# A change to a kernel

A Trainium2 kernel in Tile. Each change is traced through the code before it is run; then its result is given, and at the end why.

## The inputs

From the reference program:

~~~python
kernel_name = 'mk_xattn_ffn_d2_seqx_r4_23f0f0'
~~~

The reference program's inputs, by name, type and shape:

~~~text
x: float32 [2, 1024, 256]
ctx_1024: float32 [2, 64, 256]
L0_xattn_Wq: float32 [256, 512]
L0_xattn_Wk: float32 [256, 512]
L0_xattn_Wv: float32 [256, 512]
L0_xattn_Wo: float32 [512, 256]
L0_xattn_bo: float32 [256]
L0_ffn_W1: float32 [8, 1024, 256]
L0_ffn_b1: float32 [8, 1024]
L0_ffn_W2: float32 [8, 256, 1024]
L0_ffn_b2: float32 [8, 256]
L1_xattn_Wq: float32 [256, 256]
L1_xattn_Wk: float32 [256, 256]
L1_xattn_Wv: float32 [256, 256]
L1_xattn_Wo: float32 [256, 256]
L1_ffn_gamma_x: float32 [256]
L1_ffn_gamma_slot: float32 [256]
L1_ffn_slot_embeds: float32 [8, 128, 256]
L1_ffn_w1: float32 [256, 1024]
L1_ffn_w2: float32 [1024, 256]
~~~

## The kernel

This version passes the check below. Parts that the changes do not touch are left out, as marked.

~~~python
from contextlib import ExitStack
import concourse.bass as bass
import concourse.tile as tile
from concourse import mybir
from concourse.bass import ds, ts
from concourse.masks import make_identity
from concourse._compat import with_exitstack
FP = mybir.dt.float32
AF = mybir.ActivationFunctionType
ALU = mybir.AluOpType
AX = mybir.AxisListType
PSUM = bass.MemoryType.PSUM
P = 128
B = 2
S = 1024
D = 256
DC = D // P
NK = 64
QT = 4
QN = QT * P
NQ = B * S // QN
LN_EPS = 1e-5
RMS_EPS = 1e-12
BIG = 3.4028234e38
H0, DH0, WIN, KJ = 8, 64, 4, 16
C0 = H0 * DH0 // P
NBW = B * WIN
NG, FF = 8, 1024
OC = FF // P
GN = B * S // NG
H1, DH1 = 16, 16
C1 = H1 * DH1 // P
NPR = 4
NSLOT = 1024
EC = NSLOT // P
ST = S // P
XW = D + 2
SQ = 32
R4 = P // SQ
@with_exitstack
def tile_kernel(
# ... lines 42 to 55 left out
    w1_in: bass.AP,
    slots_in: bass.AP,
    m12_in: bass.AP,
    out: bass.AP,
):
    nc = tc.nc
    const = ctx.enter_context(tc.tile_pool(name="const", bufs=1))
    stat = ctx.enter_context(tc.tile_pool(name="stat", bufs=4))
    ps = [
        ctx.enter_context(tc.tile_pool(name=f"ps_{i}", bufs=4, space=PSUM)) for i in range(2)
    ]
    def bank(name, side=0):
        return ps[side].tile([P, 512], FP, tag="bank", name=name)
    ident = const.tile([P, P], FP, name="ident")
    make_identity(nc, ident)
    ones = const.tile([P, P], FP, name="ones")
    nc.gpsimd.memset(ones, 1.0)
    zero = const.tile([P, 1], FP, name="zero")
    nc.gpsimd.memset(zero, 0.0)
    p_half = const.tile([P, QT], FP, name="p_half")
    nc.gpsimd.memset(p_half, 0.5)
    m_half = const.tile([P, QT], FP, name="m_half")
    nc.gpsimd.memset(m_half, -0.5)
    xq = [const.tile([P, QT, D], FP, name=f"x{q}") for q in range(NQ)]
    gx = const.tile([P, DC], FP, name="gx")
    parity = const.tile([P, 2], FP, name="parity")
    nc.vector.tensor_reduce(
        parity,
        ident.rearrange("p (hp e d) -> p e hp d", e=2, d=DH1),
        AX.XY,
        ALU.add,
    )
    seT = const.tile([P, 2, DC, 512], FP, tag="seT", name="seT")
    def moments(xt, name):
        st = stat.tile([P, QT, 6], FP, tag="bn" + name[0], name=f"bn_{name}")
        mv = stat.tile([P, QT, 2], FP, tag="mv" + name[0], name=f"mv_{name}")
        for t in range(QT):
            nc.vector.bn_stats(st[:, t, :], xt[:, t, :])
            nc.vector.bn_aggr(mv[:, t, :], st[:, t, :])
        rstd = stat.tile([P, QT], FP, tag="rstd" + name[0], name=f"rstd_{name}")
        nc.gpsimd.tensor_scalar(rstd, mv[:, :, 1], LN_EPS, None, ALU.add)
        nc.gpsimd.tensor_tensor(rstd, rstd, m_half, ALU.pow)
        return mv, rstd
    def transposed(src, dst, name, side=0):
        for c in range(DC):
            pt = bank(f"pt_{name}_{c}", side)
            for t in range(QT):
                nc.tensor.transpose(pt[:, ts(t, P)], src[:, t, ts(c, P)], ident)
            nc.any.tensor_copy(dst[:, c, :], pt)
    def turned(src, dst, tr, late=False):
        for t in range(QT):
            turn = nc.vector.transpose(
                tr[:, :, :, t, :].rearrange("p r c n -> p c r n"),
                src[:, t, 0:D].rearrange("p (c r n) -> p c r n", c=DC, r=R4),
            )
            if late:
                tc.keep_in_program_order(turn)
        to = dst.rearrange("p c (t i n) -> p (c t) i n", t=QT, i=R4)
        for i in range(R4):
            for r in range(R4):
                nc.sync.dma_start(
                    out=to[ts(r, SQ), :, i, :],
                    in_=tr[ts(i, SQ), r].rearrange("p c t n -> p (c t) n"),
                )
    outr = out.rearrange("(q t p) d -> q p t d", t=QT, p=P)
    QB = NQ // B
    keep, pools = {}, {}
    def open_pool(name, **kw):
        pools[name] = ctx.enter_context(
            tc.tile_pool(name=name, bufs=1, reuse_waits="tile", **kw)
        )
        return pools[name]
    def open_keep(b):
        keep[b] = open_pool(f"keep_{b}", side=("left", "right")[b])
    xhs, xhTs = {}, {}
    lgs = [[None] * ST for _ in range(B)]
    ecs = {}
    rmaxs, zcs, mTs, mbs = {}, {}, {}, {}
    def copy(engine, dst, src):
        if engine == 0:
            nc.scalar.copy(dst, src)
        else:
            nc.vector.tensor_copy(dst, src)
    stats = {}
    def token_stats(q):
        mv, rstd = moments(xq[q], f"m_{q}")
        f = stat.tile([P, QT], FP, tag="f", name=f"f_{q}")
        nc.gpsimd.tensor_tensor(f, mv[:, :, 1], p_half, ALU.pow)
        stats[q] = mv, rstd, f
    def norm_tokens(q):
        if q not in stats:
            token_stats(q)
        mv, rstd, f = stats[q]
        tc.keep_in_program_order(
            nc.vector.tensor_scalar(f, f, float(D) ** 0.5, None, ALU.mult)
        )
        nc.vector.tensor_tensor(f, f, rstd, ALU.mult)
        nc.vector.tensor_scalar(f, f, RMS_EPS, None, ALU.max)
        nc.vector.reciprocal(f, f)
        nc.vector.tensor_tensor(f, f, rstd, ALU.mult)
        nc.vector.tensor_scalar(f, f, float(D) ** 0.5, None, ALU.mult)
        xh = keep[q // QB].tile([P, QT, XW], FP, tag=f"xh_{q % QB}", name=f"xh_{q}")
        nc.gpsimd.memset(xh[:, :, D:XW], 1.0)
        for t in range(QT):
            nc.vector.tensor_scalar(
                xh[:, t, 0:D], xq[q][:, t, :], mv[:, t, 0:1], f[:, t : t + 1],
                ALU.subtract, ALU.mult,
            )
        xhs[q] = xh
    def turn_tokens(q):
        xhT = pools["mw"].tile([P, DC, QN], FP, tag="xhT", name=f"xhT_{q}", bufs=3)
        tr = pools["mw"].tile([P, R4, DC, QT, SQ], FP, tag="tr", name=f"tr_m_{q}", bufs=2)
        turned(xhs[q], xhT, tr)
        xhTs[q] = xhT
    def logits(b, s):
        q, t = b * QB + s // QT, s % QT
        if s == 0:
            zcs[b] = stat.tile([P, ST], FP, tag="zc", name=f"zc_{b}")
            rmaxs[b] = pools["md"].tile([P, NSLOT], FP, tag="rmax", name=f"rmax_{b}")
        lg = keep[b].tile([P, NSLOT], FP, tag=f"lg_{s}", name=f"lg_{b}_{s}")
        lgs[b][s] = lg
        nm = stat.tile([P, 2], FP, tag="nm", name=f"nm_{b}_{s}")
        for n in range(NSLOT // 512):
            pl = bank(f"pl_{b}_{s}_{n}", 0)
            for dc in range(DC):
                nc.tensor.matmul(
                    pl,
                    lhsT=xhTs[q][:, dc, ts(t, P)],
                    rhs=seT[:, n, dc, :],
                    start=(dc == 0),
                    stop=(dc == DC - 1),
                )
            nc.vector.tensor_tensor_reduce(
                lg[:, ts(n, 512)], pl, zero.to_broadcast([P, 512]), -1.0,
                BIG if n == 0 else nm[:, 0:1], ALU.add, ALU.min, nm[:, n : n + 1],
            )
            rm = rmaxs[b][:, ts(n, 512)]
            if s == 1:
                nc.vector.scalar_tensor_tensor(
                    rm, lgs[b][0][:, ts(n, 512)], -1.0, pl, ALU.mult, ALU.max
                )
            elif s > 1:
                nc.vector.tensor_tensor(rm, rm, pl, ALU.max)
        if t == 0:
            ecs[q] = keep[b].tile([P, 2, QT, 512], FP, tag=f"ec_{q % QB}", name=f"ec_{q}")
        nc.scalar.activation(
            ecs[q][:, :, t, :],
            lg.rearrange("p (h n) -> p h n", h=2),
            AF.Exp,
            bias=nm[:, 1:2],
            scale=-1.0,
            accum_out=zcs[b][:, s : s + 1],
        )
    trs = {}
    def turn(q, h, late=False):
        if q < QB:
            tr = pools["m12"].tile(
                [P, R4, EC // 2, QT, SQ], FP, tag="tr", name=f"tr_{q}_{h}", bufs=2
            )
        else:
            if h == 0:
                trs[q] = keep[0].tile(
                    [P, 2, R4, EC // 2, QT, SQ], FP, tag=f"ec_{q % QB}", name=f"tr_{q}"
                )
            tr = trs[q][:, h]
        half = ecs[q][:, h]
        for t in range(QT):
            ins = nc.vector.transpose(
                tr[:, :, :, t, :].rearrange("p r c n -> p c r n"),
                half[:, t, :].rearrange("p (c r n) -> p c r n", c=EC // 2, r=R4),
            )
            if late:
                tc.keep_in_program_order(ins)
        to = half.rearrange("p a b -> p (a b)").rearrange("p (k i n) -> p k i n", i=R4, n=SQ)
        for i in range(R4):
            for r in range(R4):
                nc.sync.dma_start(
                    out=to[ts(r, SQ), :, i, :],
                    in_=tr[ts(i, SQ), r].rearrange("p c t n -> p (c t) n"),
                )
    def largest(b):
        mT = stat.tile([P, EC], FP, tag="mT", name=f"mT_{b}")
        for h in range(EC // 4):
            pm = bank(f"pm_{b}_{h}", 1)
            for c in range(4):
                nc.tensor.transpose(pm[:, ts(c, P)], rmaxs[b][:, ts(4 * h + c, P)], ident)
            nc.vector.tensor_reduce(
                mT[:, ts(h, 4)], pm.rearrange("p (c n) -> p c n", c=4), AX.X, ALU.max
            )
        dg = pools["mw"].tile([P, EC, P], FP, tag="dg", name=f"dg_{b}")
        nc.vector.tensor_tensor(
            dg,
            ident.unsqueeze(1).to_broadcast([P, EC, P]),
            mT.unsqueeze(2).to_broadcast([P, EC, P]),
            ALU.mult,
        )
        mTs[b] = dg
    def spread(b):
        dgf = mTs[b].rearrange("p c n -> p (c n)")
        mb = pools["md"].tile([P, NSLOT], FP, tag="mb", name=f"mb_{b}")
        for n in range(NSLOT // 512):
            pb = bank(f"pb_{b}_{n}", 1)
            nc.tensor.matmul(pb, lhsT=ones, rhs=dgf[:, ts(n, 512)], start=True, stop=True)
            copy(n, mb[:, ts(n, 512)], pb)
        mbs[b] = mb
    def less(b, s):
        nc.gpsimd.tensor_tensor(lgs[b][s], lgs[b][s], mbs[b], ALU.add)
    def dispatch(b, s):
        nc.scalar.activation(lgs[b][s], lgs[b][s], AF.Exp, scale=-1.0)
    slTs, prs, pts, sls, hss, m12s = {}, {}, {}, {}, {}, []
    def gather(b, c):
        pz = bank(f"psl_{b}_{c}", 0)
        for s in range(ST):
            nc.tensor.matmul(
                pz[:, 0:XW],
                lhsT=lgs[b][s][:, ts(c, P)],
                rhs=xhs[b * QB + s // QT][:, s % QT, :],
                start=(s == 0),
                stop=(s == ST - 1),
            )
        rz = stat.tile([P, 1], FP, tag="rz", name=f"rz_{b}_{c}")
        nc.vector.reciprocal(rz, pz[:, D : D + 1])
        sl = pools["m12"].tile([P, D], FP, tag="sl", name=f"sl_{b}_{c}", bufs=2)
        nc.vector.tensor_scalar(sl, pz[:, 0:D], rz, None, ALU.mult)
        sls[c] = sl
    def turn_slots(b, c):
        if c % 2 == 0:
            pts[c // 2] = bank(f"pst_{b}_{c // 2}", 1)
        pt = pts[c // 2]
        for dc in range(DC):
            nc.tensor.transpose(
                pt[:, ds(dc * 2 * P + (c % 2) * P, P)], sls[c][:, ts(dc, P)], ident
            )
        if c % 2 and c < EC - 1:
            for dc in range(DC):
                slots_out(b, c // 2, dc)
    def slots_out(b, c2, dc):
        nc.vector.tensor_scalar(
            slTs[b][:, dc, ts(c2, 2 * P)], pts[c2][:, ts(dc, 2 * P)], gx[:, dc : dc + 1],
            None, ALU.mult,
        )
    lefts, rights = [], {}
    def sum_weights():
        m1s = m12s[0]
        a11, a12 = m1s[:, 0, 0:512], m1s[:, 1, 0:512]
        a21, a22 = m1s[:, 0, 512:], m1s[:, 1, 512:]
        st = const.tile([P, DC, NSLOT], FP, tag="seT", name="m1_sums")
        s1, s2, s4 = st[:, 0, 0:512], st[:, 0, 512:], st[:, 1, 0:512]
        nc.gpsimd.tensor_tensor(s1, a21, a22, ALU.add)
        nc.gpsimd.tensor_tensor(a21, a11, a21, ALU.subtract)
        nc.gpsimd.tensor_tensor(s2, s1, a11, ALU.subtract)
        nc.gpsimd.tensor_tensor(s4, a12, s2, ALU.subtract)
        lefts.extend([a11, a12, s4, a22, s1, s2, a21])
    def sum_slots(b):
        x = slTs[b]
        b11, b12, b21, b22 = x[:, 0, 0:512], x[:, 0, 512:], x[:, 1, 0:512], x[:, 1, 512:]
        t0, t1_ = (
            keep[b].tile([P, QT, XW], FP, tag=f"xh_{i}", name=f"sl_sums_{b}_{i}").rearrange(
# ... lines 314 to 317 left out
        t1, t2, t4 = t0[:, 0:512], t0[:, 512:1024], t1_[:, 0:512]
        slots_out(b, EC // 2 - 1, 0)
        nc.vector.tensor_tensor(t1, b12, b11, ALU.subtract)
        slots_out(b, EC // 2 - 1, 1)
        nc.vector.tensor_tensor(t2, b22, t1, ALU.subtract)
        nc.vector.tensor_tensor(b12, b22, b12, ALU.subtract)
        nc.vector.tensor_tensor(t4, b21, t2, ALU.subtract)
        rights[b] = [b11, b21, b22, t4, t1, t2, b12]
    def hidden(b):
        def alone(i, j):
            to = bank(f"pmh_{b}_{j}_{i}", nb[0] % 2)
            nb[0] += 1
            nc.tensor.matmul(
                to,
                lhsT=lefts[i][:, ts(j, P)],
                rhs=slTs[b][:, i, 0:512] if i < 2 else rights[b][i],
                start=True,
                stop=True,
            )
            return to
        def gelu(h):
            nc.scalar.activation(h, h, AF.Gelu)
        NU = OC // 2
        p1s = [alone(0, 0)]
        turn_slots(b, EC - 1)
        p1s.append(alone(0, 1))
        p2 = alone(1, 0)
        sum_slots(b)
        hs = {}
        def begin(j):
            for g in range(2):
                for u in range(2):
                    fc = j + u * NU
                    if fc % 2 == 0:
                        hss[b, g, fc // 2] = keep[b].tile(
                            [P, 2, 512], FP, tag=f"lg_{4 * g + fc // 2}", name=f"mh_{b}_{g}_{fc}"
                        )
            hs[j] = [
                hss[b, g, (j + u * NU) // 2][:, j % 2, :] for g in range(2) for u in range(2)
            ]
            nc.scalar.copy(hs[j][0], p1s[j])
# ... lines 359 to 384 left out
    def next_bank(name):
        nb[0] += 1
        return bank(name, nb[0] % 2)
    def rows(to, left, right, m, steps=range(QT)):
        for k in steps:
            nc.tensor.matmul(
                to,
                lhsT=left(k, m),
                rhs=right[:, k, :],
                start=(k == 0),
                stop=(k == QT - 1),
            )
    ADD, SUB = ALU.add, ALU.subtract
    def tt(dst, x, y, op):
        nc.vector.tensor_tensor(dst, x, y, op)
    def sums(dst, x, y, op):
        for i in range(2):
            tt(dst[i], x[i], y[i], op)
    def by_tile(t):
        return t.rearrange("p (k d) -> p k d", k=QT)
    def sum_rights(m, t1, t2, t4, late=False):
        (b11, b12), (b21, b22) = m
        first = nc.vector.tensor_tensor(t1, b12, b11, SUB)
        if late:
            tc.keep_in_program_order(first)
        tt(t2, b22, t1, SUB)
        tt(t4, b21, t2, SUB)
        tt(b12, b22, b12, SUB)
    m2t = []
    def processed(b):
        m2s = m12s[1]
        right = [[m2s[:, ts(u, QT), ts(d, P)] for d in range(2)] for u in range(2)]
        if b == 0:
            t0, t1_ = (
                keep[0].tile([P, QT, XW], FP, tag=f"xh_{i}", name=f"m2_sums_{i}").rearrange(
# ... lines 420 to 426 left out
        for g in range(2):
            prs[b, g] = pools["md"].tile(
                [P, EC // 2, D], FP, tag=("rmax", "mb")[g], name=f"pr_{b}_{g}"
            )
            pr.append([prs[b, g][:, :, ts(d, P)] for d in range(2)])
# ... lines 432 to 434 left out
        def of(a):
            return lambda k, m: a[k // 2][:, k % 2, ts(m, P)]
        def prod(i, a, w):
            to = next_bank(f"pp_{b}_{i}")
            for m in range(QT):
                rows(to[:, ts(m, P)], of(a), w, m)
            return to
        p2, p1 = next_bank(f"pp_{b}_2"), next_bank(f"pp_{b}_1")
        w2, w1 = right[1][0], right[0][0]
# ... lines 444 to 451 left out
        if b == 0:
            sum_rights(right, t1, t2, t4, True)
            turn(1, 1)
        else:
# ... lines 456 to 475 left out
    def pieces(b):
        def halved(q, h):
            e = ecs[q][:, h].rearrange("p t n -> p (t n)")
            return e[:, 0:NSLOT], e[:, NSLOT:]
        def spare(i, name):
            return [
                keep[0].tile([P, NSLOT], FP, tag=f"lg_{i + j}", name=f"{name}_{j}")
                for j in range(2)
            ]
# ... lines 485 to 491 left out
    def first_sums(b):
        a11, _, a21, a22, s3 = lefts_c[b][:5]
        sums(s3, a11, a21, SUB)
        sums(a21, a21, a22, ADD)
    def combined(b):
        def kept(i, name):
            return keep[b].tile([P, 2, 512], FP, tag=f"lg_{i}", name=f"{name}_{b}")
# ... lines 499 to 505 left out
        def of(a):
            v = [i.rearrange("p (c t n) -> p c t n", c=2, t=QT) for i in a]
            return lambda k, m: v[k // 2][:, k % 2, m, :]
        def prod(i, a, w):
            to = next_bank(f"pc_{b}_{i}")
            for m in range(QT):
                rows(to[:, ts(m, P)], of(a), w, m)
            return by_tile(to)
        def add(g, d, src):
            for t in range(QT):
                add_tile(g, d, t, src[:, t, :])
        def add_tile(g, d, t, src):
            s = g * QT + t
            xt = xq[b * QB + g][:, t, :].rearrange("p (d n) -> p d n", d=2)[:, d, :]
            nc.vector.scalar_tensor_tensor(
                xt,
                src.unsqueeze(1).to_broadcast([P, d.stop - d.start, P]),
                zcs[b][:, s : s + 1],
                xt,
                ALU.mult,
                ALU.add,
            )
        def store(g, t):
            nc.sync.dma_start(
                out=outr[b * QB + g][:, t, :], in_=xq[b * QB + g][:, t, :]
            )
        lo, hi, both = slice(0, 1), slice(1, 2), slice(0, 2)
# ... lines 533 to 546 left out
        add(1, lo, p4)
        p7 = prod(7, s3, right[0][1])
        tt(u3, u3, p7, ADD)
        if b == 0:
            sums(s4, a12, s2, SUB)
        p6 = prod(6, s2, t2)
        tt(u3, u3, p6, ADD)
        add(1, both, u3)
        add(0, hi, p6)
        p5 = prod(5, a21, t1)
        add(1, hi, p5)
        for t in range(QT):
            store(1, t)
        add(0, hi, p5)
        for t in range(QT):
            p3 = next_bank(f"pc_{b}_3_{t}")[:, 0:P]
            rows(p3, of(s4), right[1][1], t)
            add_tile(0, hi, t, p3)
            store(0, t)
    with (
        tc.tile_pool(name="w1p", bufs=1, side="right") as w1p,
        tc.tile_pool(name="ln", bufs=2, side="right") as lnp,
    ):
        w1s = w1p.tile([P, 4, DC, D], FP, name="w1s")
        wk1s, wv1s, wq1s, wo1s = (w1s[:, i] for i in range(4))
        se = w1p.tile([P, EC, D], FP, name="se")
        ggb = w1p.tile([P, 2, D], FP, name="ggb")
        NCT, NPE = DC * 2 * B * NK, DC * NK
        fr = w1p.tile([P, NCT + NPE + NG * OC], FP, name="fr")
        ctxd = fr[:, 0:NCT].rearrange("p (c b e s) -> p c b e s", c=DC, b=B, e=2)
        pes = fr[:, NCT : NCT + NPE].rearrange("p (c s) -> p c s", c=DC)
        b1s = fr[:, NCT + NPE :].rearrange("p (g c) -> p g c", g=NG)
        def layernorm(xt, name, side=0):
            mv, rstd = moments(xt, name)
            hn = lnp.tile([P, QT, D], FP, tag="hn", name=f"hn_{name}")
            for t in range(QT):
                nc.vector.tensor_scalar(
                    hn[:, t, :], xt[:, t, :], mv[:, t, 0:1], rstd[:, t : t + 1],
                    ALU.subtract, ALU.mult,
                )
            hT = lnp.tile([P, DC, QN], FP, tag="hT", name=f"hT_{name}")
            transposed(hn, hT, name, side)
            return hT
        wide = ExitStack()
        wff = wide.enter_context(tc.tile_pool(name="wff", bufs=3))
        ffc = wide.enter_context(tc.tile_pool(name="ffc", bufs=1))
        weights = {}
        def load_group(g, parts=(OC,)):
            wg = wff.tile([P, OC, 2, D], FP, tag="wg", name=f"wg_{g}")
            i = 0
            for n in parts:
                nc.sync.dma_start(out=wg[:, i : i + n], in_=wff_in[g, :, i : i + n])
                i += n
            weights[g] = wg[:, :, 0, :], wg[:, :, 1, :]
        b2z = ffc.tile([P, NG, D], FP, name="b2z")
        bo_bc = ffc.tile([P, D], FP, name="bo_bc")
        mts, bss = [], []
        def product(g):
            if g not in weights:
                load_group(g)
            w1g, w2g = weights[g]
            pm = bank(f"pmt_{g}", 1)
            for oc in range(OC):
                for hc in range(DC):
                    nc.tensor.matmul(
                        pm[:, ts(hc, D)],
                        lhsT=w1g[:, oc, ts(hc, P)],
                        rhs=w2g[:, oc, :],
                        start=(oc == 0 and hc == 0),
                        stop=(oc == OC - 1 and hc == DC - 1),
                    )
            mt = ffc.tile([P, DC, D], FP, name=f"mt_{g}")
            nc.any.tensor_copy(mt, pm.rearrange("p (c n) -> p c n", c=DC))
            mts.append(mt)
        def bias_rows(g):
            acc = b2z[:, g, :]
            if g < 2:
                pp = bank(f"pp0_{g}", 1)
                for oc in range(OC):
                    j = oc % 4
                    nc.tensor.matmul(
                        pp[ds(32 * j, 32), 0:D],
                        lhsT=b1s[:, g, oc : oc + 1].to_broadcast([P, 32]),
                        rhs=weights[g][1][:, oc, :],
                        start=(oc < 4),
                        stop=(oc >= 4),
                    )
                nc.vector.scalar_tensor_tensor(
                    acc, pp[:, 0:D], 1.0 / 32.0, acc, ALU.mult, ALU.add
                )
                return
            for oc in range(OC):
                nc.vector.scalar_tensor_tensor(
                    acc, weights[g][1][:, oc, :], b1s[:, g, oc : oc + 1], acc, ALU.mult, ALU.add
                )
        def bias(g):
            pb = bank(f"pbs_{g}", 1)
            nc.tensor.matmul(pb[:, 0:D], lhsT=ones, rhs=b2z[:, g, :], start=True, stop=True)
            bs = ffc.tile([P, D], FP, name=f"bs_{g}")
            nc.any.tensor_copy(bs, pb[:, 0:D])
            bss.append(bs)
        hTfs = {}
        def norm_ff(q, side=0):
            hTfs[q] = layernorm(xq[q], f"f0_{q}", side)
        def feed_forward(q, side=0):
            for i in range(QN // GN):
                g = q * (QN // GN) + i
                xg = xq[q][:, ts(i, 2), :]
                nc.gpsimd.tensor_tensor(
                    xg, xg, bss[g].unsqueeze(1).to_broadcast([P, 2, D]), ALU.add
                )
                po = bank(f"po_{g}", side)
                for t in range(2):
                    for dc in range(DC):
# ... lines 661 to 670 left out
        def load_layer1():
            nc.sync.dma_start(out=w1s, in_=w1_in)
            nc.sync.dma_start(out=se, in_=slots_in)
            nc.sync.dma_start(out=gx, in_=gx_in)
            nc.sync.dma_start(out=ggb, in_=gammas.partition_broadcast(P))
        with tc.tile_pool(name="p0", bufs=1) as p0, tc.tile_pool(name="a0", bufs=2) as a0:
            wk0s = p0.tile([P, DC, H0 * DH0], FP, name="wk0s")
            wv0s = p0.tile([P, DC, H0 * DH0], FP, name="wv0s")
            wq0s = p0.tile([P, C0, D], FP, name="wq0s")
            wo0s = p0.tile([P, C0, D], FP, name="wo0s")
            xTs = {}
            def load_quad(q):
                xTs[q] = p0.tile([P, DC, QN], FP, tag="xT", name=f"xT{q}", bufs=3)
                nc.sync.dma_start(out=xTs[q], in_=xT[q])
                nc.sync.dma_start(out=xq[q], in_=x[q])
            nc.gpsimd.memset(b2z, 0.0)
            load_group(0, (1, 1, 2, 2, 2))
# ... lines 688 to 690 left out
            ):
                nc.sync.dma_start(out=t_, in_=s_)
            load_quad(0)
            load_group(1, (4, 4))
# ... lines 695 to 700 left out
            hcT = p0.tile([P, DC, B, NK], FP, name="hcT")
# ... lines 702 to 707 left out
            wqm = p0.tile([P, C0], FP, name="wqm")
# ... lines 709 to 714 left out
            kT = p0.tile([P, C0, P], FP, name="kT")
            vblk = p0.tile([P, C0, NBW, 2, KJ], FP, name="vblk")
# ... lines 717 to 748 left out
            wk = p0.tile([P, DC, NBW, H0 * KJ], FP, name="wk")
            for dc in range(DC):
                pws = [bank(f"pwk_{dc}_{e}") for e in range(2)]
                for c in range(C0):
                    for e in range(2):
                        r = slice(e * DH0, (e + 1) * DH0)
                        nc.tensor.matmul(
                            pws[e][:, ts(c, P)],
                            lhsT=wq0s[r, c, ts(dc, P)],
                            rhs=kT[r, c, :],
                            start=True,
                            stop=True,
                        )
                wkv = wk[:, dc].rearrange("p w (c e j) -> p e c w j", e=2, c=C0)
# ... lines 763 to 766 left out
            vw = p0.tile([P, NBW, D], FP, name="vw")
            for g in range(NBW // 2):
                pw = bank(f"pvw_{g}")
                for i in range(2):
                    for c in range(C0):
                        nc.tensor.matmul(
                            pw[ds(32 * c, 32), ts(i, D)],
                            lhsT=vblk[:, c, 2 * g + i].rearrange("p e j -> p (e j)"),
                            rhs=wo0s[:, c, :],
                            start=True,
                            stop=True,
                        )
                nc.vector.tensor_tensor(
# ... lines 780 to 785 left out
            def weigh(q):
                _, rstd = moments(xq[q], f"a0_{q}")
                psc = bank(f"psc_{q}")
                for t in range(QT):
# ... lines 790 to 797 left out
                NGR = QT * H0
                pscv = psc.rearrange("p (g j) -> p g j", j=KJ)
                mx = stat.tile([P, NGR], FP, tag="mx", name=f"mx_{q}")
                nc.vector.tensor_reduce(mx, pscv, AX.X, ALU.max)
                e_t = a0.tile([P, NGR, KJ], FP, tag="e_t", name=f"e_{q}")
# ... lines 803 to 808 left out
                sm = stat.tile([P, NGR], FP, tag="sm", name=f"sm_{q}")
                nc.vector.tensor_reduce(sm, e_t, AX.X, ALU.add)
                nc.vector.reciprocal(sm, sm)
                at = a0.tile([P, NGR, KJ], FP, tag="at", name=f"at_{q}")
# ... lines 813 to 816 left out
            def attend(q):
# ... lines 818 to 821 left out
                atT = a0.tile([P, QN], FP, tag="atT", name=f"atT_{q}")
                nc.scalar.copy(atT, pat)
                for i in range(2):
                    po = bank(f"po0_{q}_{i}")
                    for k in range(2):
                        t = 2 * i + k
                        nc.tensor.matmul(
                            po[:, ts(k, D)],
                            lhsT=atT[:, ts(t, P)],
                            rhs=vw[:, (q * QT + t) // 2, :],
                            start=True,
                            stop=True,
                        )
                    xi = xq[q][:, ts(i, 2), :]
                    nc.vector.tensor_tensor(
                        xi, xi, po.rearrange("p (t d) -> p t d", t=2), ALU.add
# ... lines 838 to 868 left out
        norm_ff(2)
        bias(5)
        bias_rows(6)
        feed_forward(2)
        bias(6)
        with (
            tc.tile_pool(name="a1c", bufs=1, side="right") as a1c,
            tc.tile_pool(name="a1", bufs=2, side="right") as a1,
        ):
            sn = a1c.tile([P, EC], FP, name="sn")
            gg = ggb[:, 0, :]
            def slot_norms():
                sq = a1c.tile([P, D], FP, name="sq")
                p_half8 = a1c.tile([P, EC], FP, name="p_half8")
                nc.gpsimd.memset(p_half8, 0.5)
                for c in range(EC):
                    nc.scalar.activation(
                        sq, se[:, c, :], AF.Square, accum_out=sn[:, c : c + 1]
                    )
                nc.gpsimd.tensor_tensor(sn, sn, p_half8, ALU.pow)
                nc.vector.tensor_scalar(sn, sn, RMS_EPS, None, ALU.max)
                nc.vector.reciprocal(sn, sn)
                nc.vector.tensor_scalar(sn, sn, float(D) ** 0.5, None, ALU.mult)
                nc.vector.tensor_tensor(gg, gg, ggb[:, 1, :], ALU.mult)
            def turn_slot_rows(h):
                for c in range(h * QT, (h + 1) * QT):
                    tc.keep_in_program_order(
                        nc.vector.scalar_tensor_tensor(
                            se[:, c, :], se[:, c, :], sn[:, c : c + 1], gg, ALU.mult, ALU.mult
                        )
                    )
                tr = lnp.tile([P, R4, DC, QT, SQ], FP, tag="tr", name=f"tr_se_{h}")
                turned(se[:, ts(h, QT), :], seT[:, h], tr, late=True)
            kblk = a1c.tile([P, C1, B, 2, NK], FP, name="kblk")
            pk = bank("pk1", 1)
            for c in range(C1):
                for dc in range(DC):
                    nc.tensor.matmul(
                        pk[:, ts(c, P)],
                        lhsT=wk1s[:, dc, ts(c, P)],
                        rhs=ctxd[:, dc, :, 0, :],
                        start=(dc == 0),
                        stop=(dc == DC - 1),
                    )
            for c in range(C1):
                for e in range(2):
                    nc.scalar.activation(
                        kblk[:, c, :, e, :],
                        pk[:, ts(c, P)].rearrange("p (b s) -> p b s", b=B),
                        AF.Copy,
                        scale=parity[:, e : e + 1],
                    )
            vblk1 = a1c.tile([P, B, H1 // 2, 2, DH1], FP, name="vblk1")
            nc.gpsimd.memset(vblk1, 0.0)
            pv = bank("pv1", 1)
            for b in range(B):
                for dc in range(DC):
                    nc.tensor.matmul(
                        pv[:, ts(b, D)],
                        lhsT=ctxd[:, dc, b].rearrange("p e s -> p (e s)"),
                        rhs=wv1s[:, dc, :],
                        start=(dc == 0),
                        stop=(dc == DC - 1),
                    )
            pvv = pv.rearrange("p (b r e d) -> p b r e d", b=B, e=2, d=DH1)
            for e in range(2):
                r = slice(e * NK, (e + 1) * NK)
                nc.scalar.copy(vblk1[r, :, :, e, :], pvv[r, :, :, e, :])
            hTs, qTs, oTs = {}, {}, {}
            def queries(q):
                qTs[q] = a1.tile([P, C1, QN], FP, tag="qT", name=f"qT_{q}")
                for c in range(C1):
                    pq = bank(f"pq_{q}_{c}", 1)
                    for dc in range(DC):
                        nc.tensor.matmul(
                            pq,
                            lhsT=wq1s[:, dc, ts(c, P)],
                            rhs=hTs[q][:, dc, :],
                            start=(dc == 0),
                            stop=(dc == DC - 1),
                        )
                    nc.any.tensor_copy(qTs[q][:, c, :], pq)
            def output(q, halves=(0, 1)):
                for i in halves:
                    pf = bank(f"pf_{q}_{i}", 1)
                    for k in range(2):
                        for c in range(C1):
                            nc.tensor.matmul(
                                pf[:, ts(k, D)],
                                lhsT=oTs[q][:, c, ts(2 * i + k, P)],
                                rhs=wo1s[:, c, :],
                                start=(c == 0),
                                stop=(c == C1 - 1),
                            )
                    xi = xq[q][:, ts(i, 2), :]
                    nc.vector.tensor_tensor(
                        xi, xi, pf.rearrange("p (t d) -> p t d", t=2), ALU.add
                    )
            slot_norms()
            hTs[0] = layernorm(xq[0], "a1_0", 1)
            product(7)
            norm_ff(NQ - 1)
            turn_slot_rows(0)
            bias_rows(7)
            vsum = a1c.tile([P, C1, B], FP, name="vsum")
            pvs = bank("pvs", 1)
            for c in range(C1):
                for b in range(B):
                    nc.tensor.matmul(
                        pvs[:, 2 * (c * B + b) : 2 * (c * B + b) + 2],
                        lhsT=vblk1[:, b, ts(c, NPR)].rearrange("p r e d -> p (r e d)"),
                        rhs=ones[:, 0:2],
                        start=True,
                        stop=True,
                    )
            nc.vector.tensor_scalar(
                vsum,
                pvs[:, 0 : 2 * C1 * B].rearrange("p (c b k) -> p c b k", c=C1, k=2)[:, :, :, 0],
                0.5,
                None,
                ALU.mult,
            )
            queries(0)
            bias(7)
            work = ExitStack()
            for q in range(NQ):
                b = q * QN // S
                oTs[q] = a1.tile([P, C1, QN], FP, tag="oT", name=f"oT_{q}")
                for c in range(C1):
                    if c == 1 and q == 0:
                        turn_slot_rows(1)
                    if c == 0 and q > 1:
                        norm_tokens(q - 2)
                        turn_tokens(q - 2)
                    psgs = [bank(f"psg_{q}_{c}_{j}") for j in range(NPR)]
                    for j in range(NPR):
                        r = ds(32 * j, 32)
                        nc.tensor.matmul(
                            psgs[j],
                            lhsT=kblk[r, c, b].rearrange("p e s -> p (e s)"),
                            rhs=qTs[q][r, c, :],
                            start=True,
                            stop=True,
                        )
                    sg = a1.tile([P, NPR, QN], FP, tag="sg", name=f"sg_{q}_{c}")
                    for j in range(NPR):
                        nc.scalar.activation(
                            sg[:, j, :], psgs[j], AF.Tanh, scale=0.5 * DH1**-0.5
                        )
                    if c == 0:
                        if q == 0:
                            feed_forward(NQ - 1, 1)
                            wide.close()
                            open_keep(0)
                            open_pool("md")
                            pools["mw"] = work.enter_context(
                                tc.tile_pool(name="mw", bufs=1, reuse_waits="tile")
                            )
                        if q + 1 < NQ:
                            hTs[q + 1] = layernorm(xq[q + 1], f"a1_{q + 1}", 1)
                        if q > 0:
                            output(q - 1, (0, 1) if q + 1 < NQ else (0,))
                        if 0 < q < 3:
                            token_stats(q - 1)
                    elif q + 1 < NQ:
                        queries(q + 1)
                    else:
                        output(q - 1, (1,))
                        logits(0, 0)
                    po = bank(f"poT_{q}_{c}", 1)
                    for j in range(NPR):
                        nc.tensor.matmul(
                            po[ds(32 * j, 32), :],
                            lhsT=vblk1[:, b, NPR * c + j].rearrange("p e d -> p (e d)"),
                            rhs=sg[:, j, :],
                            start=True,
                            stop=True,
                        )
                    nc.vector.tensor_scalar(
                        oTs[q][:, c, :], po, 0.5, vsum[:, c, b : b + 1], ALU.mult, ALU.add
                    )
            output(NQ - 1)
    ctx.enter_context(tc.manual_schedule(engines={mybir.EngineType.Activation}))
    open_keep(1)
    open_pool("slp", side="right")
    for u in range(1, B * ST + 2):
        b, s = divmod(u, ST)
        if b < B:
            if u in (1, 3):
                norm_tokens(QB + u // 2)
                turn_tokens(QB + u // 2)
            logits(b, s)
        v = u - ST
        if v == 1:
            nc.vector.reciprocal(zcs[0], zcs[0])
            largest(0)
        if v == 2:
            spread(0)
        if 2 <= v < 2 + ST:
            less(0, v - 2)
        if 3 <= v < 3 + ST:
            dispatch(0, v - 3)
    dispatch(0, ST - 1)
    nc.vector.reciprocal(zcs[1], zcs[1])
    largest(1)
    spread(1)
    work.close()
    m12 = open_pool("m12")
    ms = m12.tile([P, DC * FF + OC * D], FP, name="ms")
    m12s += [
        ms[:, 0 : DC * FF].rearrange("p (c n) -> p c n", c=DC),
        ms[:, DC * FF :].rearrange("p (c n) -> p c n", c=OC),
    ]
    nc.sync.dma_start(out=ms, in_=m12_in)
    for b in range(B):
        slTs[b] = pools["slp"].tile([P, DC, NSLOT], FP, tag="slT", name=f"slT_{b}")
        for c in range(EC):
            gather(b, c)
            if c > 0:
                turn_slots(b, c - 1)
            if b == 0 and c in (1, 3, 5):
                turn(c // 4, c // 2 % 2, c == 5)
            if b == 1 and c % 2 == 0:
                turn(QB + c // 4, c // 2 % 2, True)
            if b == 0:
                less(1, c)
                if c > 0:
                    dispatch(1, c - 1)
        if b == 0:
            dispatch(1, ST - 1)
            sum_weights()
        hidden(b)
        with tc.manual_schedule(engines={mybir.EngineType.DVE, mybir.EngineType.PE}):
            processed(b)
            combined(b)
def kernel(**inputs):
    import numpy as _np
    import concourse.bacc as _bacc
    from concourse.bass_utils import run_bass_kernel_spmd as _run
    a = {k: _np.asarray(v) for k, v in inputs.items()}
    pos = _np.arange(NK, dtype=_np.float32)[:, None]
    denom = _np.power(
        _np.float32(10000.0), 2.0 * _np.arange(D // 2, dtype=_np.float32) / _np.float32(D)
    ).astype(_np.float32)
    ang = (pos / denom).astype(_np.float32)
    pe = _np.zeros((NK, D), dtype=_np.float32)
    pe[:, 0::2] = _np.sin(ang)
    pe[:, 1::2] = _np.cos(ang)
    def by_row(t):
        return t.reshape(-1, P, t.shape[-1]).transpose(1, 0, 2)
    def flat(*ts):
        return _np.concatenate([t.reshape(P, -1) for t in ts], axis=1)
    ctx2 = _np.repeat(a["ctx_1024"][:, None], 2, axis=1).reshape(2 * B * NK, D).T
    b1 = a["L0_ffn_b1"].reshape(NG, P, OC).transpose(1, 0, 2)
    gammas = _np.stack([a["L1_ffn_gamma_x"], a["L1_ffn_gamma_slot"]])
    laid = [
        ("x", a["x"].reshape(NQ, QT, P, D).transpose(0, 2, 1, 3)),
        ("xT", a["x"].reshape(NQ, QN, DC, P).transpose(0, 3, 2, 1)),
        ("front", flat(by_row(ctx2), by_row(pe.T), b1)),
        ("wq0", by_row(a["L0_xattn_Wq"].T)),
# ... lines 1129 to 1147 left out
    ]
    nc = _bacc.Bacc("TRN2", target_bir_lowering=False, num_devices=1, dynamic_dma_scratch_size=1024)
    arrays, args = {}, []
    for name, v in laid:
        v = _np.ascontiguousarray(v)
        arrays[f"in_{name}_dram"] = v
        args.append(
            nc.dram_tensor(
# ... lines 1156 to 1158 left out
    args.append(nc.dram_tensor("out_0_dram", (B * S, D), FP, kind="ExternalOutput").ap())
    with tile.TileContext(nc) as tc:
        tile_kernel(tc, *args)
    r = _run(nc, [arrays], core_ids=[0])
    return r.results[0]["out_0_dram"].reshape(B, S, D)
~~~

## The check

Each version is built for the chip and then run in the instruction-level simulator with its race detector on. The run must end, and the outputs must be finite and agree with the reference within bounds. A version can fail by a data race, a semaphore race, a deadlock, NaN or inf, wrong values, a read of memory that it has not written, or a refusal by the build. The simulator fills memory that was never written with NaN and refuses most reads of bytes that still belong to an earlier tile. Tile gives a tile its slot at its first write; tiles of one tag take their slots in the order in which the code first writes them, while other ready work may be reordered; a deadlock over slots is found when the kernel is built.

## Change 1, to the kernel above

~~~diff
--- before.py
+++ after.py
@@ -85,7 +85,7 @@
         AX.XY,
         ALU.add,
     )
-    seT = const.tile([P, 2, DC, 512], FP, tag="seT", name="seT")
+    seT = const.tile([P, 2, R4, DC, QT, SQ], FP, tag="seT", name="seT")
     def moments(xt, name):
         st = stat.tile([P, QT, 6], FP, tag="bn" + name[0], name=f"bn_{name}")
         mv = stat.tile([P, QT, 2], FP, tag="mv" + name[0], name=f"mv_{name}")
@@ -102,7 +102,7 @@
             for t in range(QT):
                 nc.tensor.transpose(pt[:, ts(t, P)], src[:, t, ts(c, P)], ident)
             nc.any.tensor_copy(dst[:, c, :], pt)
-    def turned(src, dst, tr, late=False):
+    def squares(src, tr, late=False):
         for t in range(QT):
             turn = nc.vector.transpose(
                 tr[:, :, :, t, :].rearrange("p r c n -> p c r n"),
@@ -110,6 +110,8 @@
             )
             if late:
                 tc.keep_in_program_order(turn)
+    def turned(src, dst, tr):
+        squares(src, tr)
         to = dst.rearrange("p c (t i n) -> p (c t) i n", t=QT, i=R4)
         for i in range(R4):
             for r in range(R4):
@@ -117,6 +119,16 @@
                     out=to[ts(r, SQ), :, i, :],
                     in_=tr[ts(i, SQ), r].rearrange("p c t n -> p (c t) n"),
                 )
+    def turned_by_square(src, dst, tr, late=False):
+        squares(src, tr, late)
+        for i in range(R4):
+            for r in range(R4):
+                nc.sync.dma_start(
+                    out=dst[ts(r, SQ), i].rearrange("p c t n -> p (c t n)"),
+                    in_=tr[ts(i, SQ), r].rearrange("p c t n -> p (c t n)"),
+                )
+    def in_order(x, dc):
+        return x[:, :, dc].rearrange("p i t n -> p t i n")
     outr = out.rearrange("(q t p) d -> q p t d", t=QT, p=P)
     QB = NQ // B
     keep, pools = {}, {}
@@ -181,7 +193,7 @@
                 nc.tensor.matmul(
                     pl,
                     lhsT=xhTs[q][:, dc, ts(t, P)],
-                    rhs=seT[:, n, dc, :],
+                    rhs=in_order(seT[:, n], dc),
                     start=(dc == 0),
                     stop=(dc == DC - 1),
                 )
@@ -242,7 +254,7 @@
             nc.vector.tensor_reduce(
                 mT[:, ts(h, 4)], pm.rearrange("p (c n) -> p c n", c=4), AX.X, ALU.max
             )
-        dg = pools["mw"].tile([P, EC, P], FP, tag="dg", name=f"dg_{b}")
+        dg = pools["md"].tile([P, EC, P], FP, tag=("mb", "rmax")[b], name=f"dg_{b}")
         nc.vector.tensor_tensor(
             dg,
             ident.unsqueeze(1).to_broadcast([P, EC, P]),
@@ -576,7 +588,7 @@
         ctxd = fr[:, 0:NCT].rearrange("p (c b e s) -> p c b e s", c=DC, b=B, e=2)
         pes = fr[:, NCT : NCT + NPE].rearrange("p (c s) -> p c s", c=DC)
         b1s = fr[:, NCT + NPE :].rearrange("p (g c) -> p g c", g=NG)
-        def layernorm(xt, name, side=0):
+        def normed(xt, name):
             mv, rstd = moments(xt, name)
             hn = lnp.tile([P, QT, D], FP, tag="hn", name=f"hn_{name}")
             for t in range(QT):
@@ -584,6 +596,9 @@
                     hn[:, t, :], xt[:, t, :], mv[:, t, 0:1], rstd[:, t : t + 1],
                     ALU.subtract, ALU.mult,
                 )
+            return hn
+        def layernorm(xt, name, side=0):
+            hn = normed(xt, name)
             hT = lnp.tile([P, DC, QN], FP, tag="hT", name=f"hT_{name}")
             transposed(hn, hT, name, side)
             return hT
@@ -898,7 +913,7 @@
                         )
                     )
                 tr = lnp.tile([P, R4, DC, QT, SQ], FP, tag="tr", name=f"tr_se_{h}")
-                turned(se[:, ts(h, QT), :], seT[:, h], tr, late=True)
+                turned_by_square(se[:, ts(h, QT), :], seT[:, h], tr, late=True)
             kblk = a1c.tile([P, C1, B, 2, NK], FP, name="kblk")
             pk = bank("pk1", 1)
             for c in range(C1):
@@ -935,6 +950,11 @@
                 r = slice(e * NK, (e + 1) * NK)
                 nc.scalar.copy(vblk1[r, :, :, e, :], pvv[r, :, :, e, :])
             hTs, qTs, oTs = {}, {}, {}
+            def norm_queries(q, late=False):
+                hn = normed(xq[q], f"a1_{q}")
+                hTs[q] = a1.tile([P, R4, DC, QT, SQ], FP, tag="hTa", name=f"hTa_{q}", bufs=3)
+                tr = lnp.tile([P, R4, DC, QT, SQ], FP, tag="tr", name=f"tr_a_{q}")
+                turned_by_square(hn, hTs[q], tr, late)
             def queries(q):
                 qTs[q] = a1.tile([P, C1, QN], FP, tag="qT", name=f"qT_{q}")
                 for c in range(C1):
@@ -943,7 +963,7 @@
                         nc.tensor.matmul(
                             pq,
                             lhsT=wq1s[:, dc, ts(c, P)],
-                            rhs=hTs[q][:, dc, :],
+                            rhs=in_order(hTs[q], dc),
                             start=(dc == 0),
                             stop=(dc == DC - 1),
                         )
@@ -965,10 +985,12 @@
                         xi, xi, pf.rearrange("p (t d) -> p t d", t=2), ALU.add
                     )
             slot_norms()
-            hTs[0] = layernorm(xq[0], "a1_0", 1)
+            norm_queries(0)
             product(7)
             norm_ff(NQ - 1)
             turn_slot_rows(0)
+            norm_queries(1)
+            norm_queries(2)
             bias_rows(7)
             vsum = a1c.tile([P, C1, B], FP, name="vsum")
             pvs = bank("pvs", 1)
@@ -996,6 +1018,8 @@
                 oTs[q] = a1.tile([P, C1, QN], FP, tag="oT", name=f"oT_{q}")
                 for c in range(C1):
                     if c == 1 and q == 0:
+                        norm_queries(3, True)
+                    if c == 1 and q == 1:
                         turn_slot_rows(1)
                     if c == 0 and q > 1:
                         norm_tokens(q - 2)
@@ -1024,8 +1048,6 @@
                             pools["mw"] = work.enter_context(
                                 tc.tile_pool(name="mw", bufs=1, reuse_waits="tile")
                             )
-                        if q + 1 < NQ:
-                            hTs[q + 1] = layernorm(xq[q + 1], f"a1_{q + 1}", 1)
                         if q > 0:
                             output(q - 1, (0, 1) if q + 1 < NQ else (0,))
                         if 0 < q < 3:
@@ -1071,7 +1093,6 @@
     dispatch(0, ST - 1)
     nc.vector.reciprocal(zcs[1], zcs[1])
     largest(1)
-    spread(1)
     work.close()
     m12 = open_pool("m12")
     ms = m12.tile([P, DC * FF + OC * D], FP, name="ms")
@@ -1086,6 +1107,8 @@
             gather(b, c)
             if c > 0:
                 turn_slots(b, c - 1)
+            elif b == 0:
+                spread(1)
             if b == 0 and c in (1, 3, 5):
                 turn(c // 4, c // 2 % 2, c == 5)
             if b == 1 and c % 2 == 0:
~~~

### Trace

1. The diff in order.
 - `seT` becomes `[P, 2, R4, DC, QT, SQ]`, same tag.
 - `turned` splits into `squares` plus its old DMAs. `turned_by_square` and `in_order` are new.
 - `logits` reads `in_order(seT[:, n], dc)`.
 - `dg` moves from pool `mw` to `md`, tag `mb` for b=0 and `rmax` for b=1.
 - `normed` is split out of `layernorm`, and `turn_slot_rows` uses `turned_by_square`.
 - `norm_queries` is new (tag `hTa`, 3 bufs, in `a1`; `tr` in `lnp`), and `queries` reads `in_order(hTs[q], dc)`.
 - Calls move: tokens 0, 1, 2 before the loop, 3 at q=0 c=1; `turn_slot_rows(1)` goes to q=1 c=1.
 - `spread(1)` moves past `work.close()`, after `gather(0, 0)`.

2. Layout. Does the new order give the same columns? The 32×32 transposes put `src[i*32+n, t, c*128+r*32+a]` at `tr[i*32+a, r, c, t, n]`. The DMA copies `tr[ts(i, SQ), r]` to `dst[ts(r, SQ), i]`, so `dst[r*32+a, i, c, t, n]` holds feature c*128+r*32+a of token t*128+i*32+n. First (i=r=0): partitions 0-31 to 0-31, slot 0. Middle (i=1, r=2): 32-63 to 64-95, slot 1. Last (3,3): 96-127, slot 3. `in_order` takes `x[:, :, dc]` as (i,t,n) and reads it as (t,i,n), hence column t*128+i*32+n, the original order. All 16 DMAs together cover every partition and every i, with 2*4*32 = 256 contiguous floats per row on both sides. The values are equal.

3. Operand legality. The rhs is now `[128, 4, 4, 32]` with steps 32, 256, 1, against a `[P, 512]` output. A multi-dimensional rhs against a flat output is already taken for `rhs=ctxd[:, dc, :, 0, :]`. The extra dimension makes four counting the partition; the Trainium skill's SBUF page describes operands as a start address with step/count pairs in a 4-D layout. The partition comes from dim 0, and all later steps stay in the row (the largest reach is 1023 of 1024 floats in `hTa`, 2047 of 2048 in `seT`). The moving count is 512 and the output is one 2 KiB bank. Nothing is refused here by the printed facts.

4. `seT` reuse. `m1_sums` in tag `seT` has 2*1024 floats; the new `seT` has 2*4*2*4*32 = 2048. The sizes match, and its last readers, the `logits(1, 7)` matmuls, precede `sum_weights`.

5. `dg_0` and `mb_0` share one slot of tag `mb` (bufs=1). Can `spread(0)` lock? Code order is matmul 0 (reads `dg_0`), `copy(0, mb[:, 0:512], pb)` on ScalarE as first write of `mb_0`, matmul 1 (reads `dg_0`), copy 1 on VectorE. Copy 0 needs `dg_0` released, hence matmul 1 done. Matmul 1 needs `ones`, `dg_0` and bank `pb_0_1`. Side 1 has four banks; `pm_0_0` and `pm_0_1` are freed by VectorE reductions that must precede `dg_0`, and `pb_0_0` holds one. So matmul 1 depends on no ScalarE instruction. ScalarE alone keeps program order there, and TensorE is free to run ahead. After matmul 1, the slot goes to `mb_0`, copy 0 runs, copy 1 follows. Could copy 0 overwrite columns still being read? The slot hand-over waits for all readers of `dg_0`, so no. An equivalent shape exists: `rmax_1` is first written in `logits(1, 1)` at u=9, ahead in code of the `largest(0)` transposes that free `rmax_0`.

6. `dg_1` in tag `rmax`. Order in that tag: `rmax_0`, `rmax_1`, `dg_1`, then `pr_0_0`. `dg_1` is written from `mT`, which comes after all transposes that read `rmax_1`, so the release comes naturally. The `pr` tiles wait for the `spread(1)` matmuls, long before in the code. Tag `mb`: `dg_0`, `mb_0`, `mb_1`, `pr_0_1`. `mb_1` needs `less(0, 7)`, emitted at u=17, which waits on no later work.

7. `spread(1)` after `work.close()`. Does it still read memory from the closed pool? `dgf` now lies in `md`, which belongs to `ctx`, so `m12` taking the `mw` bytes does not touch it. At c=0, `spread(1)` precedes `less(1, 0)`, so `mbs[1]` exists under that name. Its ScalarE copy follows `dispatch(0, 7)` in ScalarE order and precedes `dispatch(1, 0)`. That order holds no backward wait.

8. Tokens. Does an early norm read stale `xq`? `norm_queries(2)` follows the printed `feed_forward(2)`; `norm_queries(3)` at q=0 c=1 follows `feed_forward(NQ - 1, 1)` at c=0. The call for quad 1 lies in the omitted lines, with only quads 2 and 3 called after them. `output(0)` comes at q=1, `output(1)` at q=2, `output(2)` at q=3 and `output(3)` after the loop; each norm comes before the update of its own quad, as formerly.

9. Rotation. `hTa_0..2` fill three slots; `hTa_3` needs `queries(0)`, placed before the loop. `queries(1)`, `(2)` and `(3)` run at c=1 of q=0, 1, 2, after their norms in code. `lnp` tag `tr` (2 bufs): `a_0, se_0, a_1, a_2, a_3, se_1`; each is freed by its own DMAs, whose destinations have slots. `hn`: `a1_0, f0_3, a1_1, a1_2, a1_3`, each freed by transposes. The kept order of `tr_a_3` needs only earlier VectorE work. `seT[:, 1]` is first read by `logits(0, 0)` at q=3 c=1, after q=1 c=1.

10. Space after `wide.close()`, bytes per partition with 32 B rounding.
 - Left: const 25760; stat visible tags 896*4 = 3584; `keep_0` 8256+32768+32768 = 73792; `md` 8192; `mw` 12288+8192 = 20480. Sum 131808.
 - Right: `w1p` 21248; `lnp` 24576; `a1c` 5216; `a1` 8192+8192+16384+12288 = 45056. Sum 96096.
 - Total 227904. The active 224 KiB less the 1024 B scratch in the `Bacc` call is 228352, leaving at most 448 B.

 Unseen small `stat` tags could use some of it, at 128 B each. The earlier total, 219712, already exceeded 208 KiB, which supports the 1024 B scratch as the deduction. While `wide` is open beside `a1c` and `a1`, 29344+82944+96096 = 208384 is smaller. It fits on the printed lines, narrowly.

11. Weighing. No certain fault was found. The largest residual risk is the narrow space margin, since parts of `attend` and `weigh` are left out. The riskiest new access is `mb_0` over `dg_0`, closed by the slot release, which waits for the second `nc.tensor.matmul(pb, lhsT=ones, ...)`, itself free of ScalarE. The forecast is that the version passes.

Verdict before the run: it passes the check (chance of passing: 82 in 100).

### Result

The version passed the check.

## Why change 1 passed

A near version deadlocked:

~~~text
DeadlockException: Deadlock detected!
Tile dg_0_1766 (needed by I-1767, InstTensorTensor from kernel.py::258) is waiting for a slot of tag 'rmax' of pool 'md' (bufs=1); all of that tag's slots are held by rmax_1_1726.
Tile nm_1_7_1851 (needed by I-1855, InstCustomDveAnt from kernel.py::200) is waiting for a slot of tag 'nm' of pool 'stat' (bufs=4); all of that tag's slots are held by nm_1_3_1790, nm_1_4_1805, nm_1_5_1821, nm_1_6_1836.
If the tiles on a line above must be live at the same time, raise bufs= for their tag or give some of them another tag.
  line 1183, in kernel: with tile.TileContext(nc) as tc:
~~~

From that version to this one:

~~~diff
--- before.py
+++ after.py
@@ -255,5 +255,5 @@
                 mT[:, ts(h, 4)], pm.rearrange("p (c n) -> p c n", c=4), AX.X, ALU.max
             )
-        dg = pools["md"].tile([P, EC, P], FP, tag="rmax", name=f"dg_{b}")
+        dg = pools["md"].tile([P, EC, P], FP, tag=("mb", "rmax")[b], name=f"dg_{b}")
         nc.vector.tensor_tensor(
             dg,
~~~

The easiest place to break was the slot that `dg_0` borrows in `md`, where each tag has one slot. The line that keeps it right is `tag=("mb", "rmax")[b]`.

With `rmax` for both, `logits(1, 1)` at u=9 writes `rmax_1` before `largest(0)` writes `dg_0`. The message shows `dg_0_1766` waiting on `rmax_1_1726`, and `nm_1_7_1851` waiting on `nm_1_3` to `nm_1_6`. The link between these two lines is likely ScalarE, which `manual_schedule` keeps in code order. `spread(0)`'s `copy(0, ...)` at u=10 needs `dg_0` through its matmul and stands before the `AF.Exp` of `logits(1, 3)`, which frees `nm_1_3`. `rmax_1` cannot be released until `logits(1, 7)` and `largest(1)`.

In `mb`, `dg_0` is the first tenant. `mb_0` waits for both `spread(0)` matmuls, neither of which needs a later ScalarE instruction. `dg_1` takes `rmax` after `largest(1)`'s transposes, and `spread(1)`'s copies follow every exponential of `logits(1, ...)`. Before the change, `tag="dg"` in `mw` kept the tiles apart.

The deciding rule, that a tag's slots go in code order of first writes, is stated with the check; the message gives the slot counts.

On a chip. No chip run of this version is shown, and a pass in the simulator leaves that open.

The trace in hindsight. Steps 5 and 6 decided it: step 5 ran `dg_0` and `mb_0` through one slot, and step 6 put `dg_1` after `rmax_1`.

Step 5, "matmul 1 depends on no ScalarE instruction", repeated in step 11 as "itself free of ScalarE", is false: `dg_0` comes from `rmax_0`, and with four `nm` slots `logits(0, 4)` needs the exponential of `logits(0, 0)`. The true fact is no later ScalarE instruction.

Step 9, "needs only earlier VectorE work", is false: `rstd` comes from `nc.gpsimd`, and `tr_a_3` needs the `nc.sync` DMAs that read `tr_a_1`.

Step 10's 227904 bytes recount correctly; the pass settles that it fits. The scratch deduction and unseen `stat` tags were guesses; step 8's quad 1 rested on left-out lines.

To carry over. When a tile moves into a one-slot tag, list that tag's first writes in code order and check that the tenant ahead can be released without an instruction that waits for the new tile, following engines held in program order by `manual_schedule`.
